# A change to a kernel

A Trainium2 kernel in Tile. Each change is traced through the code before it is run; then its result is given, and at the end why.

## The inputs

From the reference program:

~~~python
kernel_name = 'mk_gnn_resnorm_d4_gnn_r32_a3ec62'
~~~

The reference program's inputs, by name, type and shape:

~~~text
x: float32 [3125, 128]
src: int32 [100000]
dst: int32 [100000]
edge_attr_3: float32 [100000, 3]
edge_type_500: int32 [100000]
edge_type_8: int32 [100000]
node_type_4: int32 [3125]
L0_gnn_z: float32 [500, 64]
L0_gnn_Wc_w: float32 [192, 128]
L0_gnn_P_w: float32 [320, 128]
L0_gnn_y_w: float32 [128, 8]
L0_gnn_residual_weight: float32 [1]
L1_gnn_W1: float32 [128, 128]
L1_gnn_b1: float32 [128]
L1_gnn_W2: float32 [128, 128]
L1_gnn_b2: float32 [128]
L2_gnn_Wq: float32 [128, 128]
L2_gnn_Wk: float32 [128, 128]
L2_gnn_Wv: float32 [128, 128]
L2_gnn_We: float32 [3, 4]
L2_gnn_Wo: float32 [128, 128]
L2_gnn_bo: float32 [128]
L2_gnn_Wm: float32 [256, 128]
L2_gnn_bm: float32 [128]
L3_gnn_W_Q: float32 [4, 128, 128]
L3_gnn_W_K: float32 [4, 128, 128]
L3_gnn_W_V: float32 [4, 128, 128]
L3_gnn_W_edge: float32 [8, 128, 128]
L3_gnn_mu: float32 [8]
~~~

## The kernel

This version passes the check below. Parts that the changes do not touch are left out, as marked.

~~~python
from contextlib import ExitStack
import concourse.bass as bass
import concourse.tile as tile
from concourse import mybir
from concourse.masks import make_identity
from concourse._compat import with_exitstack
F32 = mybir.dt.float32
F16 = mybir.dt.float16
BF16 = mybir.dt.bfloat16
I32 = mybir.dt.int32
AF = mybir.ActivationFunctionType
OP = mybir.AluOpType
AX = mybir.AxisListType
PSUM = bass.MemoryType.PSUM
DRAM = bass.MemoryType.DRAM
P = 128
N = 3125
NT = 25
NP = NT * P
E = 100000
EC = 784
# ... lines 22 to 24 left out
W = 8
D = 128
# ... lines 27 to 29 left out
NET = 8
H = 8
R = 64
# ... lines 33 to 36 left out
CAP = [57, 42, 40, 39, 38, 37, 36, 35, 35, 34, 33, 33, 32, 31, 31, 30, 30, 29, 28, 28, 27, 26, 25, 24, 21]
assert len(CAP) == NT
OFF = [sum(CAP[:t]) for t in range(NT + 1)]
NS = OFF[NT]
PW = 6
ETAIL = 128
assert max(CAP) <= ETAIL and W <= ETAIL
FAR = float(1 << 20)
LOW = -1e30
NEG = -3e38
NB = [3] * 3 + [2] * (NT - 4) + [1]
CW = 512
# ... lines 49 to 51 left out
def chunks(t):
    return [(s, min(W, CAP[t] - s)) for s in range(0, CAP[t], W)]
def segments(t):
    cs = chunks(t)
    n = -(-len(cs) // 3)
    runs = [cs[i * len(cs) // n:(i + 1) * len(cs) // n] for i in range(n)]
    return [(run[0][0], sum(run[-1]), run) for run in runs]
def runs(t):
    n = (3 * CAP[t] + 2 * W) // (4 * W)
    k, part = CAP[t] // W, CAP[t] % W
    rest = [part] * (part > 0) + [W] * (k - n)
# ... lines 63 to 65 left out
        mult = (i + 1) * n // k > i * n // k
# ... lines 67 to 72 left out
def tile_gnn(ctx, tc, a, out):
    nc = tc.nc
    V, A, G, T = nc.vector, nc.scalar, nc.gpsimd, nc.tensor
    const = ctx.enter_context(tc.tile_pool(name="const", bufs=1))
    dram = ctx.enter_context(tc.tile_pool(name="dram", bufs=1, space=DRAM))
    late = ctx.enter_context(tc.tile_pool(name="late", bufs=1))
    early = ExitStack()
    slots = early.enter_context(tc.tile_pool(name="slots", bufs=1))
    def indirect(ap):
        return bass.IndirectOffsetOnAxis(ap=ap, axis=0)
    def gather(dst, table, idx, **kw):
        return G.indirect_dma_start(out=dst, out_offset=None, in_=table, in_offset=indirect(idx), **kw)
    def scatter(table, idx, src, **kw):
        return G.indirect_dma_start(out=table, out_offset=indirect(idx), in_=src, in_offset=None, **kw)
    def unordered(group, inst, reason):
        tc.declare_no_dep(inst.ins, group=group, reason=reason)
        tc.add_to_no_dep_group(group, inst.ins)
# ... lines 90 to 104 left out
    before = const.tile([P, SUP * P], BF16, name="before")
# ... lines 106 to 122 left out
    real = const.tile([P, 1], F32, name="real")
    V.tensor_scalar(real, rowid, float(N - (NT - 1) * P), None, op0=OP.is_lt)
    def load_edges(dst, src, fill=None):
# ... lines 126 to 131 left out
        def __init__(self, nm, key, kp, kw, ps):
            digit = kp.tile([P, EC], I32, name="digit")
            V.tensor_scalar(digit, key, 127, None, op0=OP.bitwise_and)
            self.lo = kp.tile([P, EC], BF16, name="lo")
            V.tensor_copy(self.lo, digit)
            digit2 = kp.tile([P, EC], I32, name="digit2")
            V.tensor_scalar(digit2, key, 7, None, op0=OP.arith_shift_right)
            hi = kp.tile([P, EC], BF16, name="hi")
            V.tensor_copy(hi, digit2)
            self.mid = kp.tile([P, EC], F32, name="mid")
            V.tensor_scalar(self.mid, key, float(-KMID), None, op0=OP.add)
            self.mid16 = kp.tile([P, EC], F16, name="mid16")
            V.tensor_copy(self.mid16, self.mid)
            self.ohhi = kp.tile([P, EC // CH, HB, CH], BF16, name="ohhi")
            hist = ps.tile([P, HB], F32, name="hist")
            for i in range(EC // CH):
                cols = slice(i * CH, (i + 1) * CH)
                V.tensor_tensor(self.ohhi[:, i], hi[:, cols].unsqueeze(1).to_broadcast([P, HB, CH]),
                                each_of[:, :HB, :], op=OP.is_equal)
                oh = kw.tile([P, P, CH], BF16, name="ohlo_a")
                V.tensor_tensor(oh, self.lo[:, cols].unsqueeze(1).to_broadcast([P, P, CH]), each_of, op=OP.is_equal)
                for j in range(CH):
                    T.matmul(hist, oh[:, :, j], self.ohhi[:, i, :, j], start=(i + j == 0),
                             stop=(i * CH + j == EC - 1))
            self.deg = kp.tile([P, NT], F32, name="deg")
            V.tensor_copy(self.deg, hist[:, :NT])
# ... lines 158 to 209 left out
    def edge_table(key, unsorted, payload, between):
        table = dram.tile([E + ETAIL, PW], I32, name="edge_table")
        keep = const.tile([P, NT, 4], F32, name="order_sb_d")
        with tc.tile_pool(name="key_d", bufs=1) as kp, tc.tile_pool(name="kw_d", bufs=3) as kw, \
                tc.tile_pool(name="kps_d", bufs=1, space=PSUM) as ps:
# ... lines 215 to 231 left out
            run = kp.tile([P, NT + 1, P], BF16, name="run")
# ... lines 233 to 241 left out
            total = kp.tile([P, P], F32, name="total")
# ... lines 243 to 251 left out
                at = kw.tile([P, 4, P], F32, name="at")
# ... lines 253 to 279 left out
                put = kw.tile([P, NT, 4], F32, name="put")
# ... lines 281 to 310 left out
    V.tensor_scalar(yw8, yw, 0.8, None, op0=OP.mult)
# ... lines 312 to 315 left out
        V.tensor_scalar(yw2, yw, 0.2, None, op0=OP.mult)
        for src, dst in ((w0[:, D:2 * D], w0[:, 3 * D:3 * D + H]), (w0[:, :D], w0[:, 3 * D + H:]),
                         (zw[:, :D], zw[:, 2 * D:])):
# ... lines 319 to 325 left out
        def table(src, n, width, w, dst, parts=None):
            for r in range(0, dst.shape[0], P):
                k = min(P, n - r)
                xt = tp.tile([P, width], F32, name=f"xt{width}")
                if k < P:
                    G.memset(xt, 0.0)
                nc.sync.dma_start(xt[:k], src[r:r + k])
                xps = ps.tile([P, P], F32, name="xps", tag="ohT_ps")
                T.transpose(xps[:width], xt, ident)
                xT = tp.tile([P, P], F32, name="xT")
                A.activation(xT[:width], xps[:width], AF.Copy)
                hps = ps.tile([P, HC], F32, name="hps", tag="look", bufs=2)
                T.matmul(hps, xT[:width], w, start=True, stop=True)
                h = tp.tile([P, HC + R], F32, name="h")
                A.activation(h[:, :HC], hps, AF.Copy)
                if parts is not None:
                    V.tensor_copy(h[:, HC:], xt)
                    rest = tp.tile([P, R], F32, name="rest")
                    for i in range(3):
                        p = parts[:, r // P, i * R:(i + 1) * R]
                        V.tensor_copy(p, xt if i == 0 else rest)
                        if i < 2:
                            V.tensor_sub(rest, xt if i == 0 else rest, p)
                nc.sync.dma_start(dst[r:r + P], h[:, :dst.shape[1]])
        table(a["L0_gnn_z"], NREL, R, zw[:R], z_tab, zq)
        table(a["x"], N, D, w0[:, D:D + HC], h_tab)
    with tc.tile_pool(name="edges", bufs=1) as ep:
        each_of = ep.tile([P, P, CH], BF16, name="each_of")
        V.tensor_copy(each_of, digits.unsqueeze(2).to_broadcast([P, P, CH]))
        dst = ep.tile([P, EC + 1], I32, name="dst")
# ... lines 356 to 359 left out
                nc.sync.dma_start(dst[p0:p1, EC:], bass.AP(a["dst"].tensor, a["dst"].offset + (p0 + 1) * EC,
                                                           [[EC, p1 - p0], [1, 1]]))
# ... lines 362 to 388 left out
        with tc.tile_pool(name="fallp", bufs=1, space=PSUM) as ps:
# ... lines 390 to 393 left out
        with tc.tile_pool(name="tab", bufs=3) as tp:
            edge_tab, order_d = edge_table(dst[:, :EC], unsorted, pay, lambda ps: tables(tp, ps))
    class Order:
        def __init__(self, nm, rec):
            self.node = late.tile([P, NT], I32, name=f"node_{nm}")
            V.tensor_copy(self.node, rec[:, :, 0])
            self.start = late.tile([P, NT], F32, name=f"start_{nm}")
            V.tensor_copy(self.start, rec[:, :, 1])
            self.deg = late.tile([P, NT], F32, name=f"deg_{nm}")
            V.tensor_copy(self.deg, rec[:, :, 2])
            self.type = late.tile([P, NT], F32, name=f"type_{nm}")
            V.tensor_copy(self.type, rec[:, :, 3])
            deg1 = late.tile([P, NT], F32, name=f"deg1_{nm}")
            V.tensor_scalar(deg1, self.deg, 1.0, None, op0=OP.max)
            self.rdeg = late.tile([P, NT], F32, name=f"rdeg_{nm}")
            V.reciprocal(self.rdeg, deg1)
        def ids(self, t):
            return self.node[:, t:t + 1]
    od = Order("d", order_d)
# ... lines 413 to 418 left out
    with tc.tile_pool(name="overp", bufs=1, space=PSUM) as ps:
# ... lines 420 to 423 left out
        V.tensor_scalar(rounds, rounds0, 3, None, op0=OP.arith_shift_right)
    mask = late.tile([P, NS], F32, name="mask")
    rel = slots.tile([P, NS], I32, name="rel")
    srcx = late.tile([P, NS], I32, name="srcx")
    srclo = slots.tile([P, NS], F32, name="srclo")
    srchi = slots.tile([P, NS], BF16, name="srchi")
    pay_tab = dram.tile([P, NS * PW], I32, name="pay_tab")
    rel_tab = dram.tile([-(-NS // P) * P, P], F16, name="rel_tab")
    with tc.tile_pool(name="srcp", bufs=1) as sp, tc.tile_pool(name="srcq", bufs=2, space=PSUM) as ps:
        pay_sb = sp.tile([P, NS, PW], I32, name="pay_sb")
# ... lines 434 to 442 left out
            live = sp.tile([P, max(CAP)], F32, name="live", bufs=2)
# ... lines 444 to 449 left out
        V.tensor_scalar(rel, rel, float(PADREL), None, op0=OP.add)
        V.tensor_scalar(srcs, srcs, float(NP), None, op0=OP.add)
        digit = sp.tile([P, NS], I32, name="digit")
        V.tensor_scalar(digit, srcs, 127, None, op0=OP.bitwise_and)
        V.tensor_scalar(srclo, digit, 1.0, None, op0=OP.add)
        V.tensor_scalar(digit, srcs, 7, None, op0=OP.arith_shift_right)
# ... lines 456 to 479 left out
    def count_up(pool, ps):
        up = ps.tile([P, P, 2], BF16, name="c_up")
        of = up.rearrange("p d s -> p (d s)")
        ri = pool.tile([P, 1], I32, name="c_ri")
        V.tensor_copy(ri, rowid)
        V.tensor_scalar(ri, ri, 1, None, op0=OP.arith_shift_right)
# ... lines 486 to 492 left out
    def one_hots(to, nums, n, up, of=P):
# ... lines 494 to 498 left out
    def counts(t, cp, ps, up):
# ... lines 500 to 508 left out
        V.tensor_tensor_scan(inc, oh, oh, 0.0, op0=OP.add, op1=OP.max)
# ... lines 510 to 535 left out
        for s0 in range(0, n, SG):
# ... lines 537 to 556 left out
        for c in range(NCW):
# ... lines 558 to 560 left out
            for j0 in range(0, w // P, SG // nb):
                tiles = range(j0, min(w // P, j0 + SG // nb))
                e0, n2 = nb * (CW // P * c + j0), nb * len(tiles)
# ... lines 564 to 582 left out
    def behind(pool, body):
        cur = pool.tile([P, NT], F32, name="cur", bufs=1)
        V.tensor_add(cur, od.start, caps)
        left = pool.tile([P, NT], F32, name="left", bufs=1)
        V.tensor_sub(left, od.deg, caps)
        trips = nc.values_load(rounds, min_val=0, max_val=E)
        with tc.For_i(0, trips, 1):
            live = pool.tile([P, NT], F32, name="live")
# ... lines 591 to 595 left out
            for t in range(NT):
                pl = pool.tile([P, W, PW], I32, name="pl")
                gather(pl.rearrange("p s w -> p (s w)"), edge_tab, rowi[:, t:t + 1])
                mk = pool.tile([P, W], F32, name="mk")
                V.tensor_scalar(mk, slotid[:, :W], left[:, t:t + 1], NEG, op0=OP.is_ge, op1=OP.mult)
                on = pool.tile([P, W], F32, name="on")
                V.tensor_scalar(on, slotid[:, :W], left[:, t:t + 1], None, op0=OP.is_lt)
                rl = pool.tile([P, W], I32, name="rl")
                V.scalar_tensor_tensor(rl, pl[:, :, 1], float(-PADREL), on, op0=OP.add, op1=OP.mult)
                V.tensor_scalar(rl, rl, float(PADREL), None, op0=OP.add)
                body(t, pl, mk, rl)
            V.tensor_scalar(cur, cur, float(W), None, op0=OP.add)
            V.tensor_scalar(left, left, float(-W), None, op0=OP.add)
    def softmax(pool, lg, n, heads, m, l, ex=None):
        corr, rest = weights(pool, lg, n, heads, m, l, ex)
        rest()
        return corr
    def weights(pool, lg, n, heads, m, l, ex=None):
        ex = lg if ex is None else ex
        mx = pool.tile([P, heads], F32, name="mx")
        V.tensor_reduce(mx, lg.rearrange("p s h -> p h s"), AX.X, OP.max)
        mn = pool.tile([P, heads], F32, name="mn")
        V.tensor_max(mn, m, mx)
        corr = pool.tile([P, heads], F32, name="corr")
        V.tensor_sub(corr, m, mn)
        V.tensor_sub(lg, lg, mn.unsqueeze(1).to_broadcast([P, n, heads]))
        A.activation(ex, lg, AF.Exp)
        A.activation(corr, corr, AF.Exp)
        def rest():
            V.tensor_copy(m, mn)
            sm = pool.tile([P, heads], F32, name="sm")
            V.tensor_reduce(sm, ex.rearrange("p s h -> p h s"), AX.X, OP.add)
            V.tensor_mul(l, l, corr)
            V.tensor_add(l, l, sm)
        return corr, rest
# ... lines 631 to 648 stand in the diff
        xT = pool.tile([P, P], F32, name=name)
        A.activation(xT, tp, AF.Copy)
        return xT
    def layernorm(pool, dst, y, t):
        st = pool.tile([P, 6], F32, name="bn_st")
        V.bn_stats(st, y)
        mv = pool.tile([P, 2], F32, name="bn_mv")
        V.bn_aggr(mv, st)
        sd = pool.tile([P, 1], F32, name="bn_sd")
        V.tensor_scalar(sd, mv[:, 1:2], 1e-5, None, op0=OP.add)
        A.activation(sd, sd, AF.Sqrt)
        rs = pool.tile([P, 1], F32, name="bn_rs")
        V.reciprocal(rs, sd)
        if t == NT - 1:
            V.tensor_mul(rs, rs, real)
        V.tensor_scalar(dst, y, mv[:, 0:1], rs, op0=OP.subtract, op1=OP.mult)
    def row_of(pool, v, n, name):
        t = pool.tile([P, n], F32, name=name)
        nc.sync.dma_start(t, v.rearrange("(o n) -> o n", o=1).to_broadcast([P, n]))
        return t
    def put(table, o, t, rows):
        unordered(f"rows_{table.name}", scatter(table, o.ids(t), rows), "nodes differ")
    x1_tab = dram.tile([NP, D], F32, name="x1_tab")
    xq_tab = dram.tile([NP, 2 * D], F32, name="xq_tab")
    kv_tab = dram.tile([NP, 2 * D], F32, name="kv_tab")
# ... lines 674 to 676 left out
    with tc.tile_pool(name="l0", bufs=2) as wp, tc.tile_pool(name="l0s", bufs=1) as sp, \
            tc.tile_pool(name="l0p", bufs=2, space=PSUM) as ps, tc.tile_pool(name="l0q", bufs=1, space=PSUM) as ps1, \
            tc.tile_pool(name="cnt", bufs=1) as cp:
        w1T = transposed(sp, ps1, load(sp, a["L1_gnn_W1"], "w1"), "w1T", "misc")
        rw = row_of(sp, a["L0_gnn_residual_weight"], 1, "rw")
        m = sp.tile([P, NT, H], F32, name="m")
        V.memset(m, LOW)
# ... lines 684 to 726 left out
        def halved(v, n, last=None):
# ... lines 728 to 736 left out
        def gathered(hq, idx, rl, n, za, lg_ps, g=None):
# ... lines 738 to 802 left out
        def spread(ac, hs, ex, n):
            val = hs[:, :n, D:2 * D]
# ... lines 805 to 808 left out
        def behind0(t, pl, mk, rl):
            _, hq = prologue(t, own(t))
            ac, za, az = sums_of(t)
            lg_ps = ps1.tile([P, max(CAP), H], F32, name="lg")
            hs = gathered(hq, lambda s: pl[:, s, 0:1], rl, W, za, lg_ps)
            lg = masked(lg_ps, [(0, W, hs)], W, mk)
            corr = softmax(wp, lg[:, :W], W, H, m[:, t, :], l[:, t, :])
# ... lines 816 to 823 left out
        steps = all_counts()
        n_steps = sum(4 + -(-CAP[t] // SG) + NCW for t in range(NT))
        done = 0.0
        def close(t, x, hw, ac, za, zbT):
# ... lines 828 to 852 left out
            rl = wp.tile([P, H], F32, name="rcl")
            V.reciprocal(rl, l[:, t, :])
            V.tensor_mul(mf[:, 1:, :], mf[:, 1:, :], rl.unsqueeze(1).to_broadcast([P, 2, H]))
            def heads(ap):
# ... lines 857 to 877 left out
            rest = wp.tile([P, D], F32, name="rest")
# ... lines 879 to 886 left out
        def pay_some(parts):
            for _ in range(-(-len(owed) // parts) if owed else 0):
                owed.pop(0)()
        for t in range(NT):
            n = CAP[t]
# ... lines 892 to 894 left out
            ac, za, _ = sums_of(t)
            lg_ps = ps1.tile([P, max(CAP), H], F32, name="lg")
            zbT = wp.tile([P, P], F32, name="zbT")
            unset = True
            for run in runs(t):
                hss = []
                for i, (s0, w, mult) in enumerate(run):
                    o = OFF[t] + s0
                    if s0 + w == n and t + 1 < NT:
                        ahead = x_next, prologue(t + 1, x_next)
                    if mult:
                        hs = multiplied(hq, o, w, zbT, unset, lg_ps[:, s0:s0 + w], g)
                        unset = False
                    else:
                        hs = gathered(hq, lambda s: srcx[:, o + s:o + s + 1], rel[:, o:o + w], w, za,
                                      lg_ps[:, s0:s0 + w], g)
                    g += -(-w // 4)
                    hss.append((s0 - run[0][0], w, hs))
                    pay_some(len(run) - i if len(runs(t)) > 1 else max(1, len(run) - 1 - i))
                    done += n_steps * w / NS
                    while done > 0:
                        next(steps, None)
                        done -= 1
                s0, s1 = run[0][0], sum(run[-1][:2])
                with tc.high_priority(offset=AHEAD):
                    lg = masked(lg_ps[:, s0:s1], hss, s1 - s0, mask[:, OFF[t] + s0:OFF[t] + s1])
                    corr, rest = weights(wp, lg[:, :s1 - s0], s1 - s0, H, m[:, t, :], l[:, t, :])
                    faded(ac, corr, H)
                    rest()
                for q, w, hs in hss:
# ... lines 925 to 930 stand in the diff
        more = sp.tile([P, 1], F32, name="more")
        V.tensor_reduce(more, crowd, AX.X, OP.max)
        V.tensor_scalar(more, more, 0.0, None, op0=OP.is_gt)
        roundf = sp.tile([1, 1], F32, name="roundf")
        V.tensor_copy(roundf, rounds)
        generali = sp.tile([1, 1], I32, name="generali")
        V.tensor_add(generali, more[0:1, :], roundf)
        general = nc.values_load(generali, min_val=0, max_val=E)
        rows = sp.tile([1, 1], I32, name="rows")
        sums = sp.tile([P, NP], F32, name="sums")
        G.memset(sums, 0.0)
        with tc.If(general > 0):
            with tc.tile_pool(name="l1g", bufs=1) as gp, tc.tile_pool(name="l1gp", bufs=1, space=PSUM) as ps:
# ... lines 944 to 948 left out
                V.tensor_reduce(mostd, od.deg, AX.X, OP.max)
                T.transpose(mostp, mostd.to_broadcast([P, P]), ident)
                mosti = gp.tile([1, 1], I32, name="mosti")
                V.tensor_reduce(mosti, mostp[0:1, :], AX.X, OP.max)
                V.tensor_scalar(mosti, mosti, float(W - 1), None, op0=OP.add)
                V.tensor_scalar(rows, mosti, 3, None, op0=OP.arith_shift_right)
                trips = nc.values_load(rows, min_val=0, max_val=E)
                yg = [ps.tile([P, CW], F32, name=f"yg{c}") for c in range(NCW)]
                for t in range(NT):
# ... lines 958 to 960 left out
                    V.tensor_copy(cur, od.start[:, t:t + 1])
                    left = gp.tile([P, 1], F32, name="left")
                    V.tensor_copy(left, od.deg[:, t:t + 1])
                    with tc.For_i(0, trips, 1):
# ... lines 965 to 970 left out
                        pl = gp.tile([P, W, PW], I32, name="pl")
                        gather(pl.rearrange("p s w -> p (s w)"), edge_tab, rowi)
                        on = gp.tile([P, W], F32, name="on")
                        V.tensor_scalar(on, slotid[:, :W], left, None, op0=OP.is_lt)
                        at = gp.tile([P, W], F32, name="at")
# ... lines 976 to 980 left out
                        V.tensor_scalar(left, left, float(-W), None, op0=OP.add)
# ... lines 982 to 995 left out
        ps1 = ctx1.enter_context(tc.tile_pool(name="l1p", bufs=1, space=PSUM))
# ... lines 997 to 999 left out
        b2 = row_of(sp, a["L1_gnn_b2"], D, "b2")
        wqkv2 = sp.tile([P, 3 * D], F32, name="wqkv2")
        for i, k in enumerate("qkv"):
            nc.sync.dma_start(wqkv2[:, i * D:(i + 1) * D], a[f"L2_gnn_W{k}"])
        deg1 = sp.tile([P, NT], F32, name="deg1")
        V.tensor_scalar(deg1, outdeg, 1.0, None, op0=OP.max)
        rdeg1 = sp.tile([P, NT], F32, name="rdeg1")
        V.reciprocal(rdeg1, deg1)
        dT_ps = ps1.tile([NT, P], F32, name="dT_ps", tag="tp")
        T.transpose(dT_ps, deg1, ident)
        dT = sp.tile([NT, P], F32, name="dT")
        V.tensor_copy(dT, dT_ps)
        degrow = sp.tile([1, NP], F32, name="degrow")
# ... lines 1013 to 1018 stand in the diff
            nc.sync.dma_start(cs[:, :, :w], c_tab[c * P:(c + 1) * P].rearrange("p (t w) -> p t w", w=CW)[:, :, :w])
            y_ps = ps1.tile([P, CW], F32, name="y_ps", bufs=2)
            T.matmul(y_ps[:, :w], b1, degrow[:, c * CW:c * CW + w], start=True, stop=False)
            for t in range(NT):
# ... lines 1023 to 1026 left out
            A.activation(hT[:, :w], hT[:, :w], AF.Relu)
            for i in range(w // P):
# ... lines 1029 to 1033 left out
                V.scalar_tensor_tensor(y, o_ps, rdeg1[:, j:j + 1], xn[:, j, :], op0=OP.mult, op1=OP.add)
                xq = wp.tile([P, 2 * D], F32, name="xq")
                layernorm(wp, xq[:, :D], y, j)
                x2T = transposed(wp, ps1, xq[:, :D], "x2T")
                p_ps = ps1.tile([P, 3 * D], F32, name="p_ps", bufs=2)
                T.matmul(p_ps, x2T, wqkv2, start=True, stop=True)
                V.tensor_copy(xq[:, D:], p_ps[:, :D])
                kv = wp.tile([P, 2 * D], F32, name="kv")
# ... lines 1042 to 1091 stand in the diff
        nc.sync.dma_start(bo, a["L2_gnn_bo"].rearrange("(p o) -> p o", o=1))
        wm = sp.tile([P, 2, D], F32, name="wm")
        nc.sync.dma_start(wm, a["L2_gnn_Wm"].rearrange("(k p) o -> p k o", p=P))
        bm = row_of(sp, a["L2_gnn_bm"], D, "bm")
        NTY = 4
        wqkv = sp.tile([P, NTY, 3 * D], F32, name="wqkv")
        for i, k in enumerate("QKV"):
# ... lines 1099 to 1101 left out
        mu = row_of(sp, a["L3_gnn_mu"], NET, "mu")
        V.tensor_scalar(mu, mu, D ** -0.5, None, op0=OP.mult)
        is_t = sp.tile([P, NTY, NT], F32, name="is_t")
        for k in range(NTY):
            V.tensor_scalar(is_t[:, k, :], od.type, float(k), None, op0=OP.is_equal)
        def closing(t, scale):
            an = wp.tile([P, D], F32, name="an")
            V.tensor_tensor(an.rearrange("p (h d) -> p h d", h=H2),
                            accb[:, t, :].rearrange("p (h d) -> p h d", h=H2),
                            scale.unsqueeze(2).to_broadcast([P, H2, D // H2]), op=OP.mult)
            aT = transposed(wp, ps1, an, "aT")
            o_ps = ps1.tile([P, P], F32, name="o_ps", tag="dense")
            T.matmul(o_ps, wo, aT, start=True, stop=True)
            oT = wp.tile([P, P], F32, name="oT")
            A.activation(oT, o_ps, AF.Identity, bias=bo)
            xT = transposed(wp, ps1, xb[:, t, :], "xT")
# ... lines 1118 to 1179 stand in the diff
        few = sp.tile([P, NT, H2], F32, name="few")
        V.scalar_tensor_tensor(few, l, 1e-12, has2, op0=OP.is_lt, op1=OP.mult)
        few1 = sp.tile([P, 1], F32, name="few1")
        V.tensor_reduce(few1, few, AX.XY, OP.add)
        few_ps = ps1.tile([1, 1], F32, name="few_ps", tag="tp")
        T.matmul(few_ps, few1, ones[:, :1], start=True, stop=True)
        fewi = sp.tile([1, 1], I32, name="fewi")
        V.tensor_copy(fewi, few_ps)
        again = nc.values_load(fewi, min_val=0, max_val=NP * H2)
        with tc.If(again > 0):
            V.tensor_scalar(l, l, 1e-12, None, op0=OP.max)
# ... lines 1191 to 1254 stand in the diff
    from concourse.bass_utils import run_bass_kernel_spmd
    nc = bacc.Bacc("TRN2", target_bir_lowering=False, num_devices=1)
    arrays, aps = {}, {}
    for name, v in inputs.items():
# ... lines 1259 to 1261 left out
    out = nc.dram_tensor("out", (N, D), F32, kind="ExternalOutput").ap()
# ... lines 1263 to 1265 left out
~~~

## The check

Each version is built for the chip and then run in the instruction-level simulator with its race detector on. The run must end, and the outputs must be finite and agree with the reference within bounds. A version can fail by a data race, a semaphore race, a deadlock, NaN or inf, wrong values, a read of memory that it has not written, or a refusal by the build. The simulator fills memory that was never written with NaN and refuses most reads of bytes that still belong to an earlier tile. Tile gives a tile its slot at its first write; tiles of one tag take their slots in the order in which the code first writes them, while other ready work may be reordered; a deadlock over slots is found when the kernel is built.

## Change 1, to the kernel above

~~~diff
--- before.py
+++ after.py
@@ -631,18 +631,6 @@
     def faded(acc, corr, heads):
         acch = acc.rearrange("p (h d) -> p h d", h=heads)
         V.tensor_mul(acch, acch, corr.unsqueeze(2).to_broadcast([P, heads, D // heads]))
-    def weigh(pool, acc, val, ex, n, heads):
-        msg = pool.tile([P, W, D], F32, name="msg")
-        V.tensor_tensor(msg[:, :n, :].rearrange("p s (h d) -> p s h d", h=heads),
-                        val.rearrange("p s (h d) -> p s h d", h=heads),
-                        ex.unsqueeze(3).to_broadcast([P, n, heads, D // heads]), op=OP.mult)
-        u = pool.tile([P, D], F32, name="u", bufs=1)
-        V.tensor_reduce(u, msg[:, :n, :].rearrange("p s d -> p d s"), AX.X, OP.add)
-        V.tensor_add(acc, acc, u)
-    def query(ps, q):
-        qp = ps.tile([P, D], F32, name="qp", bufs=2)
-        A.activation(qp, q, AF.Copy)
-        return qp
     def transposed(pool, ps, x, name, tag="tp"):
         tp = ps.tile([P, P], F32, name="tp", tag=tag)
         T.transpose(tp, x, ident)
@@ -925,6 +913,12 @@
                     owed.append(lambda ac=ac, hs=hs, lg=lg, q=q, w=w: spread(ac, hs, lg[:, q:q + w], w))
             owed.append(lambda t=t, x=x, hw=hw, ac=ac, za=za, zbT=zbT: close(t, x, hw, ac, za, zbT))
         pay_some(1)
+    early.close()
+    H2 = 4
+    mid = ctx.enter_context(tc.tile_pool(name="mid", bufs=1))
+    bias = mid.tile([P, NS, H2], F32, name="bias")
+    idx3 = mid.tile([P, NS], I32, name="idx3")
+    we = row_of(mid, a["L2_gnn_We"].rearrange("k h -> (k h)"), 3 * H2, "we")
     with ExitStack() as ctx1, tc.tile_pool(name="l1", bufs=2) as wp, tc.tile_pool(name="l1s", bufs=1) as sp:
         u1 = sp.tile([P, NT, 3, D], BF16, name="u1")
         nc.sync.dma_start(u1, u_tab.rearrange("p (t k d) -> p t k d", t=NT, k=3))
@@ -1013,6 +1007,15 @@
         nc.sync.dma_start(degrow, dT)
         xn = sp.tile([P, NT, D], F32, name="xn")
         nc.sync.dma_start(xn, x1_tab.rearrange("(t p) d -> p t d", p=P))
+        with tc.tile_pool(name="l1pay", bufs=1) as pp:
+            pays = pp.tile([P, NS, PW], I32, name="pays")
+            nc.sync.dma_start(pays.rearrange("p s w -> p (s w)"), pay_tab)
+            V.tensor_copy(idx3, pays[:, :, 2])
+            for h in range(H2):
+                for k in range(3):
+                    V.scalar_tensor_tensor(bias[:, :, h], pays.bitcast(F32)[:, :, 3 + k],
+                                           we[:, k * H2 + h:k * H2 + h + 1], mask if k == 0 else bias[:, :, h],
+                                           op0=OP.mult, op1=OP.add)
         for c in range(NCW):
             w = min(CW, NP - c * CW)
             cs = wp.tile([P, NT, CW], BF16, name="cs")
@@ -1042,50 +1045,167 @@
                 A.activation(kv, p_ps[:, D:], AF.Copy)
                 nc.sync.dma_start(kv_tab[j * P:(j + 1) * P], kv)
                 nc.sync.dma_start(xq_tab[j * P:(j + 1) * P], xq)
-    early.close()
-    H2 = 4
     big = ctx.enter_context(tc.tile_pool(name="big", bufs=1))
     xqb = big.tile([P, NT, 2 * D], F32, name="xqb")
     xb, qb = xqb[:, :, :D], xqb[:, :, D:]
     accb = big.tile([P, NT, D], F32, name="accb")
-    pay_sb = big.tile([P, NS, PW], I32, name="pay_sb")
-    nc.sync.dma_start(pay_sb.rearrange("p s w -> p (s w)"), pay_tab)
+    eps = big.tile([P, 1], F32, name="eps")
+    V.memset(eps, 1e-5)
+    def query(ps, q, scale):
+        qp = ps.tile([P, D], F32, name="qp", bufs=2)
+        A.activation(qp, q, AF.Copy, scale=scale)
+        return qp
+    def keyed(kv, qp, n):
+        k = kv[:, :n, :D]
+        V.tensor_mul(k, k, qp.unsqueeze(1).to_broadcast([P, n, D]))
+    def scored(kv, n, heads, lg):
+        V.tensor_reduce(lg, kv[:, :n, :D].rearrange("p s (h d) -> p s h d", h=heads), AX.X, OP.add)
+    def weighed(kv, n, heads, ex):
+        v = kv[:, :n, D:].rearrange("p s (h d) -> p s h d", h=heads)
+        V.tensor_tensor(v, v, ex.unsqueeze(3).to_broadcast([P, n, heads, D // heads]), op=OP.mult)
+    def summed(pool, kv, n):
+        u = pool.tile([P, D], F32, name="u", bufs=3)
+        V.tensor_reduce(u, kv[:, :n, D:].rearrange("p s d -> p d s"), AX.X, OP.add)
+        return u
+    def least(pool, lg, heads):
+        mx = pool.tile([P, heads], F32, name="mx")
+        V.tensor_reduce(mx, lg.rearrange("p s h -> p h s"), AX.X, OP.min)
+        return mx
+    def merged(pool, lg, n, heads, m, l, ex):
+        mx = least(pool, lg, heads)
+        mn = pool.tile([P, heads], F32, name="mn")
+        V.tensor_tensor(mn, m, mx, op=OP.min)
+        corr = pool.tile([P, heads], F32, name="corr")
+        V.tensor_sub(corr, mn, m)
+        V.tensor_sub(lg, lg, mn.unsqueeze(1).to_broadcast([P, n, heads]))
+        A.activation(ex, lg, AF.Exp, scale=-1.0)
+        A.activation(corr, corr, AF.Exp)
+        V.tensor_copy(m, mn)
+        sm = pool.tile([P, heads], F32, name="sm")
+        V.tensor_reduce(sm, ex.rearrange("p s h -> p h s"), AX.X, OP.add)
+        V.tensor_mul(l, l, corr)
+        V.tensor_add(l, l, sm)
+        return corr
+    def normed(pool, dst, y, t):
+        st = pool.tile([P, 6], F32, name="bn_st")
+        V.bn_stats(st, y)
+        yield 0
+        mv = pool.tile([P, 2], F32, name="bn_mv")
+        V.bn_aggr(mv, st)
+        sd = pool.tile([P, 1], F32, name="bn_sd")
+        A.activation(sd, mv[:, 1:2], AF.Sqrt, bias=eps)
+        yield 1
+        rs = pool.tile([P, 1], F32, name="bn_rs")
+        V.reciprocal(rs, sd)
+        yield 0
+        if t == NT - 1:
+            V.tensor_mul(rs, rs, real)
+            yield 0
+        V.tensor_scalar(dst, y, mv[:, 0:1], rs, op0=OP.subtract, op1=OP.mult)
+    class Lanes:
+        def __init__(self):
+            self.now, self.lanes = 0, {k: [] for k in LANES}
+        def add(self, lane, steps, wait=0):
+            self.lanes[lane].append([steps, self.now + wait])
+        def busy(self):
+            return any(self.lanes.values())
+        def slot(self):
+            self.now += 1
+            for lane in self.lanes.values():
+                if lane and self.now > lane[0][1]:
+                    wait = next(lane[0][0], None)
+                    if wait is None:
+                        lane.pop(0)
+                    else:
+                        lane[0][1] = self.now + wait
+    class Group:
+        def __init__(self, k, t, run, lg):
+            self.k, self.t, self.run, self.lg = k, t, run, lg
+            self.s0, self.s1 = run[0][0], sum(run[-1])
+            self.n, self.o = self.s1 - self.s0, OFF[t] + self.s0
+            self.kvs, self.open, self.left = [], True, len(run)
+    def passes(pool, heads, groups, rows, chain, faded_in, added, finished):
+        lanes, ready = Lanes(), []
+        def opened(g, ex):
+            for (c0, w), kv in zip(g.run, g.kvs):
+                ready.append((g, kv, w, ex[:, c0 - g.s0:c0 - g.s0 + w]))
+        def older(g):
+            return any(r[0].k < g.k - 1 for r in ready)
+        def add_up(g, u, first):
+            added(g, u, first)
+            g.left -= 1
+            if not g.left and g.last:
+                while g.open:
+                    yield 0
+                finished(lanes, g.t)
+            yield 0
+        def beat(key=None, score=None):
+            part = ready.pop(0) if ready else None
+            if key:
+                key()
+                lanes.slot()
+            if part:
+                g, kv, w, ex = part
+                first = g.left == len(g.run)
+                weighed(kv, w, heads, ex)
+                if first:
+                    faded_in(g)
+                lanes.slot()
+            if score:
+                score()
+                lanes.slot()
+            if part:
+                u = summed(pool, kv, w)
+                lanes.add("sum", add_up(g, u, first), 1)
+            if part or not key:
+                lanes.slot()
+        for g in groups:
+            for c0, w in g.run:
+                kv, qp = rows(g, c0, w)
+                g.kvs.append(kv)
+                beat(lambda: keyed(kv, qp, w), lambda: scored(kv, w, heads, g.lg[:, c0 - g.s0:c0 - g.s0 + w]))
+            lanes.add("chain", chain(g, opened, older))
+        while lanes.busy() or ready:
+            beat()
+        return lanes
+    LANES = ("sum", "chain", "close", "table", "put")
+    ORDERED = {mybir.EngineType.DVE, mybir.EngineType.Activation}
     with tc.tile_pool(name="l2", bufs=2) as wp, tc.tile_pool(name="l2s", bufs=1) as sp, \
             tc.tile_pool(name="l2p", bufs=1, space=PSUM) as ps1:
-        we = row_of(sp, a["L2_gnn_We"].rearrange("k h -> (k h)"), 3 * H2, "we")
         weT = we.rearrange("p (k h) -> p h k", k=3)
         m = sp.tile([P, NT, H2], F32, name="m")
-        V.memset(m, LOW)
+        V.memset(m, -LOW)
+        ml = sp.tile([P, NT, H2], F32, name="ml")
         l = sp.tile([P, NT, H2], F32, name="l")
         V.memset(l, 0.0)
         V.memset(accb, 0.0)
         for t in range(NT):
             gather(xqb[:, t, :], xq_tab, od.ids(t))
-        def rows2(qp, pl, n, lg):
-            kv = wp.tile([P, W, 2 * D], F32, name="kv", bufs=8)
+        def rows2(idx, n):
+            kv = wp.tile([P, W, 2 * D], F32, name="kv", bufs=10)
             for s in range(n):
-                gather(kv[:, s, :], kv_tab, pl[:, s, 0:1])
-            qk = wp.tile([P, W, D], F32, name="qk")
-            V.tensor_mul(qk[:, :n], kv[:, :n, :D], qp.unsqueeze(1).to_broadcast([P, n, D]))
-            V.tensor_reduce(lg, qk[:, :n].rearrange("p s (h d) -> p s h d", h=H2), AX.X, OP.add)
+                gather(kv[:, s, :], kv_tab, idx(s))
             return kv
-        def biased(pl, n, lg, mk):
-            eb = wp.tile([P, 5 * W, H2, 3], F32, name="eb")
-            V.tensor_tensor(eb[:, :n], pl.bitcast(F32)[:, :, 3:6].unsqueeze(2).to_broadcast([P, n, H2, 3]),
-                            weT.unsqueeze(1).to_broadcast([P, n, H2, 3]), op=OP.mult)
-            bias = wp.tile([P, max(CAP), H2], F32, name="bias")
-            V.tensor_reduce(bias[:, :n], eb[:, :n], AX.X, OP.add)
-            V.scalar_tensor_tensor(lg, lg, (D // H2) ** -0.5, bias[:, :n], op0=OP.mult, op1=OP.add)
-            V.scalar_tensor_tensor(lg, lg, 0.2, lg, op0=OP.mult, op1=OP.max)
-            V.tensor_add(lg, lg, mk.unsqueeze(2).to_broadcast([P, n, H2]))
+        def query2(t):
+            return query(ps1, qb[:, t, :], -(D // H2) ** -0.5)
         def behind2(t, pl, mk, rl):
-            lg = wp.tile([P, max(CAP), H2], F32, name="lg")
-            kv = rows2(query(ps1, qb[:, t, :]), pl, W, lg[:, :W])
-            biased(pl, W, lg[:, :W], mk)
-            ex = ps1.tile([P, max(CAP), H2], F32, name="ex")
-            corr = softmax(wp, lg[:, :W], W, H2, m[:, t, :], l[:, t, :], ex[:, :W])
+            kv = rows2(lambda s: pl[:, s, 0:1], W)
+            lg = wp.tile([P, 3 * W, H2], F32, name="lg", bufs=3)[:, :W]
+            keyed(kv, query2(t), W)
+            scored(kv, W, H2, lg)
+            eb = sp.tile([P, W, H2, 3], F32, name="eb")
+            V.tensor_tensor(eb, pl.bitcast(F32)[:, :, 3:6].unsqueeze(2).to_broadcast([P, W, H2, 3]),
+                            weT.unsqueeze(1).to_broadcast([P, W, H2, 3]), op=OP.mult)
+            ebs = sp.tile([P, W, H2], F32, name="ebs")
+            V.tensor_reduce(ebs, eb, AX.X, OP.add)
+            V.tensor_add(ebs, ebs, mk.unsqueeze(2).to_broadcast([P, W, H2]))
+            V.tensor_sub(lg, lg, ebs)
+            V.scalar_tensor_tensor(lg, lg, 0.2, lg, op0=OP.mult, op1=OP.min)
+            ex = ps1.tile([P, 3 * W, H2], F32, name="ex", bufs=2)[:, :W]
+            corr = merged(wp, lg, W, H2, m[:, t, :], l[:, t, :], ex)
             faded(accb[:, t, :], corr, H2)
-            weigh(wp, accb[:, t, :], kv[:, :, D:], ex[:, :W], W, H2)
+            weighed(kv, W, H2, ex)
+            V.tensor_add(accb[:, t, :], accb[:, t, :], summed(wp, kv, W))
         behind(wp, behind2)
         wo = load(sp, a["L2_gnn_Wo"], "wo")
         bo = sp.tile([P, 1], F32, name="bo")
@@ -1118,62 +1238,126 @@
             h_ps = ps1.tile([P, D], F32, name="h_ps", tag="dense")
             T.matmul(h_ps, xT, wm[:, 0, :], start=True, stop=False)
             T.matmul(h_ps, oT, wm[:, 1, :], start=False, stop=True)
+            yield 2
             y = wp.tile([P, D], F32, name="y")
             V.tensor_add(y, h_ps, bm)
+            yield 0
             V.scalar_tensor_tensor(y, y, 0.0, xb[:, t, :], op0=OP.max, op1=OP.add)
-            layernorm(wp, xb[:, t, :], y, t)
-        def table3(t):
-            of = wp.tile([P, NTY, P], F32, name="of", bufs=1)
+            yield 0
+            yield from normed(wp, xb[:, t, :], y, t)
+        def masks(t):
+            of = wp.tile([P, NTY, P], F32, name="of")
             for k in range(NTY):
                 V.tensor_scalar(of[:, k, :], ident, is_t[:, k, t:t + 1], None, op0=OP.mult)
-            xk_ps = ps1.tile([P, NTY, P], F32, name="xk_ps", tag="dense")
+                yield 0
+            return of
+        def table3(t, of, out_rows):
+            xk_ps = ps1.tile([P, NTY, P], F32, name="xk_ps", tag="t3", bufs=2)
             T.matmul(xk_ps, xb[:, t, :], of, start=True, stop=True)
+            yield 0
             xkT = wp.tile([P, NTY, P], F32, name="xkT", bufs=1)
             A.activation(xkT, xk_ps, AF.Copy)
-            p_ps = ps1.tile([P, 3 * D], F32, name="p_ps")
+            p_ps = ps1.tile([P, 3 * D], F32, name="p_ps", tag="t3", bufs=2)
             for k in range(NTY):
                 T.matmul(p_ps, xkT[:, k, :], wqkv[:, k, :], start=(k == 0), stop=(k == NTY - 1))
+            yield 1
             qkv = wp.tile([P, 3 * D], F32, name="qkv")
             A.activation(qkv, p_ps, AF.Copy)
-            V.tensor_copy(qb[:, t, :], qkv[:, :D])
             kT = transposed(wp, ps1, qkv[:, D:2 * D], "kT")
             rows = wp.tile([P, NET, 2 * D], F32, name="rows")
+            es = []
             for e0 in range(0, NET, 4):
-                e_ps = ps1.tile([P, 4, D], F32, name="e_ps", bufs=2)
+                e_ps = ps1.tile([P, 4, D], F32, name="e_ps", tag="t3", bufs=2)
                 T.matmul(e_ps, kT, wed[:, e0:e0 + 4, :], start=True, stop=True)
-                V.tensor_mul(rows[:, e0:e0 + 4, :D], e_ps, mu[:, e0:e0 + 4].unsqueeze(2).to_broadcast([P, 4, D]))
+                es.append(e_ps)
             A.activation(rows[:, :, D:], qkv[:, 2 * D:].unsqueeze(1).to_broadcast([P, NET, D]), AF.Copy)
+            V.tensor_copy(qb[:, t, :], qkv[:, :D])
+            yield 1
+            for i, e_ps in enumerate(es):
+                V.tensor_mul(rows[:, 4 * i:4 * i + 4, :D], e_ps,
+                             mu[:, 4 * i:4 * i + 4].unsqueeze(2).to_broadcast([P, 4, D]))
+                yield 0
+            out_rows(t, rows)
+        def put3(t, rows):
             put(ktv_tab, od, t, rows.rearrange("p e f -> p (e f)"))
-        for t in range(NT):
-            qp = query(ps1, qb[:, t, :])
-            for s0, s1, run in segments(t):
-                lg = wp.tile([P, max(CAP), H2], F32, name="lg")
-                parts = []
-                for c0, w in run:
-                    o = OFF[t] + c0
-                    parts.append(rows2(qp, pay_sb[:, o:o + w], w, lg[:, c0 - s0:c0 - s0 + w]))
-                n, o = s1 - s0, OFF[t] + s0
-                biased(pay_sb[:, o:o + n], n, lg[:, :n], mask[:, o:o + n])
-                ex = ps1.tile([P, max(CAP), H2], F32, name="ex")
-                corr, rest = weights(wp, lg[:, :n], n, H2, m[:, t, :], l[:, t, :], ex[:, :n])
-                faded(accb[:, t, :], corr, H2)
-                for (c0, w), kv in zip(run, parts):
-                    weigh(wp, accb[:, t, :], kv[:, :w, D:], ex[:, c0 - s0:c0 - s0 + w], w, H2)
-                rest()
-            rl = wp.tile([P, H2], F32, name="rl")
-            V.tensor_scalar(rl, l[:, t, :], 1e-12, None, op0=OP.max)
-            V.reciprocal(rl, rl)
-            closing(t, rl)
-            table3(t)
+            yield 0
+        def chain2(g, opened, older):
+            n, t = g.n, g.t
+            lg = g.lg[:, :n]
+            V.tensor_sub(lg, lg, bias[:, g.o:g.o + n])
+            yield 0
+            V.scalar_tensor_tensor(lg, lg, 0.2, lg, op0=OP.mult, op1=OP.min)
+            yield 0
+            mx = least(wp, lg, H2)
+            yield 0
+            mn = ml[:, t, :] if g.last else wp.tile([P, H2], F32, name="mn")
+            V.tensor_tensor(mn, tops[t], mx, op=OP.min)
+            yield 0
+            corr = wp.tile([P, H2], F32, name="corr3", bufs=3)
+            V.tensor_sub(corr, mn, tops[t])
+            tops[t] = mn
+            yield 0
+            while older(g):
+                yield 0
+            V.tensor_sub(lg, lg, mn.unsqueeze(1).to_broadcast([P, n, H2]))
+            ex = ps1.tile([P, 3 * W, H2], F32, name="ex", bufs=2)[:, :n]
+            A.activation(corr, corr, AF.Exp)
+            A.activation(ex, lg, AF.Exp, scale=-1.0)
+            yield 0
+            g.corr = corr
+            opened(g, ex)
+            yield 0
+            sm = wp.tile([P, H2], F32, name="sm")
+            V.tensor_reduce(sm, ex.rearrange("p s h -> p h s"), AX.X, OP.add)
+            yield 0
+            V.tensor_mul(l[:, t, :], l[:, t, :], corr)
+            yield 0
+            V.tensor_add(l[:, t, :], l[:, t, :], sm)
+            g.open = False
+        def fade2(g):
+            faded(accb[:, g.t, :], g.corr, H2)
+        def add2(g, u, first):
+            V.tensor_add(accb[:, g.t, :], accb[:, g.t, :], u)
+        def finished2(lanes, t):
+            def out_rows(t, rows):
+                lanes.add("put", put3(t, rows), 16)
+            def steps():
+                rl = wp.tile([P, H2], F32, name="rl")
+                V.tensor_scalar(rl, l[:, t, :], 1e-12, None, op0=OP.max)
+                yield 0
+                V.reciprocal(rl, rl)
+                yield 0
+                yield from closing(t, rl)
+                lanes.add("table", table())
+            def table():
+                of = yield from masks(t)
+                yield from table3(t, of, out_rows)
+            lanes.add("close", steps())
+        def groups2():
+            k = 0
+            for t in range(NT):
+                for s0, s1, run in segments(t):
+                    g = Group(k, t, run, wp.tile([P, 3 * W, H2], F32, name="lg", bufs=3))
+                    g.last = s1 == CAP[t]
+                    k += 1
+                    yield g
+        qps = {0: query2(0)}
+        tops = {t: m[:, t, :] for t in range(NT)}
+        def main2(g, c0, w):
+            kv = rows2(lambda s: srcx[:, OFF[g.t] + c0 + s:OFF[g.t] + c0 + s + 1], w)
+            if c0 == 0 and g.t + 1 < NT:
+                qps[g.t + 1] = query2(g.t + 1)
+            return kv, qps[g.t]
+        with tc.manual_schedule(engines=ORDERED):
+            passes(wp, H2, groups2(), main2, chain2, fade2, add2, finished2)
         mx = sp.tile([P, 1], F32, name="mx_all")
-        V.tensor_reduce(mx, m, AX.XY, OP.max)
+        V.tensor_reduce(mx, ml, AX.XY, OP.min)
         mt = ps1.tile([P, P], F32, name="tp")
         T.transpose(mt, mx.to_broadcast([P, P]), ident)
         top = sp.tile([P, 1], F32, name="top")
-        V.tensor_reduce(top, mt, AX.X, OP.max)
+        V.tensor_reduce(top, mt, AX.X, OP.min)
         f = sp.tile([P, NT, H2], F32, name="f")
-        V.tensor_scalar(f, m, top, None, op0=OP.subtract)
-        A.activation(f, f, AF.Exp)
+        A.activation(f, ml, AF.Exp, scale=-1.0, bias=top)
         has2 = sp.tile([P, NT, H2], F32, name="has2")
         V.tensor_scalar(has2, l, 0.0, None, op0=OP.is_gt)
         V.tensor_mul(l, l, f)
@@ -1191,64 +1375,99 @@
             rl2 = sp.tile([P, NT, H2], F32, name="rl2")
             V.reciprocal(rl2, l)
             V.tensor_mul(f, f, rl2)
+            def anew(t):
+                yield from closing(t, f[:, t, :])
+                of = yield from masks(t)
+                yield from table3(t, of, lambda t, rows: list(put3(t, rows)))
             for t in range(NT):
                 gather(xqb[:, t, :], xq_tab, od.ids(t))
-                closing(t, f[:, t, :])
-                table3(t)
+                for _ in anew(t):
+                    pass
     with tc.tile_pool(name="l3", bufs=2) as wp, tc.tile_pool(name="l3s", bufs=1) as sp, \
             tc.tile_pool(name="l3p", bufs=1, space=PSUM) as ps1:
         ktv = ktv_tab.rearrange("n (e f) -> (n e) f", e=NET)
         m = sp.tile([P, NT, 1], F32, name="m")
-        V.memset(m, -1e9)
+        V.memset(m, 1e9)
         l = sp.tile([P, NT, 1], F32, name="l")
         V.memset(l, 0.0)
         V.memset(accb, 0.0)
-        def rows3(qp, pl, n, lg):
-            kv = wp.tile([P, W, 2 * D], F32, name="kv", bufs=12)
+        def rows3(idx, n):
+            kv = wp.tile([P, W, 2 * D], F32, name="kv", bufs=14)
             for s in range(n):
-                gather(kv[:, s, :], ktv, pl[:, s, 2:3])
-            qk = wp.tile([P, W, D], F32, name="qk")
-            V.tensor_mul(qk[:, :n], kv[:, :n, :D], qp.unsqueeze(1).to_broadcast([P, n, D]))
-            V.tensor_reduce(lg, qk[:, :n], AX.X, OP.add)
+                gather(kv[:, s, :], ktv, idx(s))
             return kv
+        def query3(t):
+            return query(ps1, qb[:, t, :], -1.0)
         def behind3(t, pl, mk, rl):
-            lg = wp.tile([P, max(CAP), 1], F32, name="lg")
-            kv = rows3(query(ps1, qb[:, t, :]), pl, W, lg[:, :W, 0])
-            V.tensor_add(lg[:, :W, 0], lg[:, :W, 0], mk)
-            ex = ps1.tile([P, max(CAP), 1], F32, name="ex", bufs=2)
-            corr = softmax(wp, lg[:, :W], W, 1, m[:, t, :], l[:, t, :], ex[:, :W])
+            kv = rows3(lambda s: pl[:, s, 2:3], W)
+            lg = wp.tile([P, max(CAP), 1], F32, name="lg", bufs=3)[:, :W]
+            keyed(kv, query3(t), W)
+            scored(kv, W, 1, lg)
+            V.tensor_sub(lg[:, :, 0], lg[:, :, 0], mk)
+            ex = ps1.tile([P, max(CAP), 1], F32, name="ex", bufs=3)[:, :W]
+            corr = merged(wp, lg, W, 1, m[:, t, :], l[:, t, :], ex)
             faded(accb[:, t, :], corr, 1)
-            weigh(wp, accb[:, t, :], kv[:, :, D:], ex[:, :W], W, 1)
+            weighed(kv, W, 1, ex)
+            V.tensor_add(accb[:, t, :], accb[:, t, :], summed(wp, kv, W))
         behind(wp, behind3)
-        to_put = None
-        for t in range(NT):
-            n = CAP[t]
-            qp = query(ps1, qb[:, t, :])
-            lg = wp.tile([P, max(CAP), 1], F32, name="lg")
-            parts = []
-            for s0, w in chunks(t):
-                o = OFF[t] + s0
-                parts.append(rows3(qp, pay_sb[:, o:o + w], w, lg[:, s0:s0 + w, 0]))
-            V.tensor_add(lg[:, :n, 0], lg[:, :n, 0], mask[:, OFF[t]:OFF[t + 1]])
-            ex = ps1.tile([P, max(CAP), 1], F32, name="ex", bufs=2)
-            if to_put is not None:
-                unordered("out", scatter(out, od.ids(to_put[0]), to_put[1], bounds_check=N - 1, oob_is_err=False),
-                          "nodes differ")
-            corr, rest = weights(wp, lg[:, :n], n, 1, m[:, t, :], l[:, t, :], ex[:, :n])
-            faded(accb[:, t, :], corr, 1)
-            for (s0, w), kv in zip(chunks(t), parts):
-                weigh(wp, accb[:, t, :], kv[:, :w, D:], ex[:, s0:s0 + w], w, 1)
-            rest()
-            rl = wp.tile([P, 1], F32, name="rcl")
-            V.tensor_scalar(rl, l[:, t, :], 1e-10, None, op0=OP.add)
-            V.reciprocal(rl, rl)
-            y = wp.tile([P, D], F32, name="y")
-            V.scalar_tensor_tensor(y, accb[:, t, :], rl, xb[:, t, :], op0=OP.mult, op1=OP.add)
-            o = wp.tile([P, D], F32, name="o")
-            layernorm(wp, o, y, t)
-            to_put = t, o
-        unordered("out", scatter(out, od.ids(to_put[0]), to_put[1], bounds_check=N - 1, oob_is_err=False),
-                  "nodes differ")
+        def chain3(g, opened, older):
+            n, t = g.n, g.t
+            lg = g.lg[:, :n, 0]
+            V.tensor_sub(lg, lg, mask[:, g.o:g.o + n])
+            yield 0
+            mx = least(wp, g.lg[:, :n], 1)
+            yield 0
+            mn = wp.tile([P, 1], F32, name="mn")
+            V.tensor_tensor(mn, m[:, t, :], mx, op=OP.min)
+            yield 0
+            while older(g):
+                yield 0
+            ex = ps1.tile([P, max(CAP), 1], F32, name="ex", bufs=3)[:, :n]
+            corr = wp.tile([P, 1], F32, name="corr3", bufs=3)
+            sm = wp.tile([P, 1], F32, name="sm")
+            A.activation(ex[:, :, 0], lg, AF.Exp, scale=-1.0, bias=mn, accum_out=sm)
+            A.activation(corr, m[:, t, :], AF.Exp, scale=-1.0, bias=mn)
+            yield 0
+            g.corr = corr
+            opened(g, ex)
+            yield 0
+            V.scalar_tensor_tensor(l[:, t, :], l[:, t, :], corr, sm, op0=OP.mult, op1=OP.add)
+            yield 0
+            V.tensor_scalar(l[:, t, :], l[:, t, :], 1e-10, None, op0=OP.add)
+            yield 0
+            V.reciprocal(l[:, t, :], l[:, t, :])
+            g.open = False
+        def add3(g, u, first):
+            ac = accb[:, g.t, :]
+            if first:
+                V.scalar_tensor_tensor(ac, ac, g.corr, u, op0=OP.mult, op1=OP.add)
+            else:
+                V.tensor_add(ac, ac, u)
+        def put_out(t, o):
+            unordered("out", scatter(out, od.ids(t), o, bounds_check=N - 1, oob_is_err=False), "nodes differ")
+            yield 0
+        def finished3(lanes, t):
+            def steps():
+                y = wp.tile([P, D], F32, name="y")
+                V.scalar_tensor_tensor(y, accb[:, t, :], l[:, t, :], xb[:, t, :], op0=OP.mult, op1=OP.add)
+                yield 0
+                o = wp.tile([P, D], F32, name="o", bufs=4)
+                yield from normed(wp, o, y, t)
+                lanes.add("put", put_out(t, o), 20)
+            lanes.add("close", steps())
+        def groups3():
+            for t in range(NT):
+                g = Group(t, t, chunks(t), wp.tile([P, max(CAP), 1], F32, name="lg", bufs=3))
+                g.last = True
+                yield g
+        qps = {0: query3(0)}
+        def main3(g, c0, w):
+            kv = rows3(lambda s: idx3[:, OFF[g.t] + c0 + s:OFF[g.t] + c0 + s + 1], w)
+            if c0 == 0 and g.t + 1 < NT:
+                qps[g.t + 1] = query3(g.t + 1)
+            return kv, qps[g.t]
+        with tc.manual_schedule(engines=ORDERED):
+            passes(wp, 1, groups3(), main3, chain3, lambda g: None, add3, finished3)
 def kernel(**inputs):
     import numpy as np
     import concourse.bacc as bacc
~~~

### Trace

1. The diff in order.
 - `weigh` and `query` go from the shared helpers.
 - `early.close()` and `H2` move ahead of L1. A pool `mid` gets `bias` [P,NS,4], `idx3` [P,NS] and `we`.
 - L1 gains a pool `l1pay` with `pays` [P,NS,6], read from `pay_tab`, which fills `idx3` and `bias`.
 - `pay_sb` goes. `eps`, `keyed`, `scored`, `weighed`, `summed`, `merged`, `normed`, `Lanes`, `Group` and `passes` arrive.
 - L2: negated logits, `ml`, `kv` bufs 10, `lg` bufs 3 of [P,24,4], `ex` bufs 2 in PSUM, tag `t3` bufs 2, and `closing`/`table3` as generators. The main loop runs under `tc.manual_schedule(engines=ORDERED)` with DVE and Activation.
 - The global maximum becomes a minimum, and `anew` drives the rerun.
 - L3: `kv` bufs 14, `lg` bufs 3, `ex` bufs 3, `chain3`, `put_out`.

2. Who writes the moved data? `V.tensor_copy(idx3, pays[:, :, 2])` fills all 821 columns before `rows3` reads `idx3`. For each h, `bias[:, :, h]` starts at k=0 with `mask` as the addend, and k=1,2 add on. `eps` is set by `V.memset(eps, 1e-5)` before any Sqrt. `ml[:, t, :]` is written by the `g.last` group of each t, so the final reduce reads no unset column. Closed.

3. Sign check. `query2` scales by -(32)^-0.5, so lg is the negated score, and `lg - bias` negates score plus bias. `min(0.2x, x)` is the negation of the old `max(0.2y, y)`. The mask now goes through the leak: if a masked value is -3e38, it becomes about +6e37 after negation, far above the start value 1e30 of `m`, so exp gives 0. The correction factor `exp(mn - m)` matches a running minimum. No fault.

4. PSUM in L2: `qp` 2, `tp` 1, `ex` 2, `dense` 1, `t3` 2, which is 8 banks, exactly the count the Trainium skill gives in its PSUM page. In `table3`, `xk_ps` and `p_ps` are read by ACT before the two `e_ps` take their slots, and the `table` lane runs one table at a time. L3 uses 2+3. These fit.

5. SBUF: `kv` grows by 16 KiB to 80 KiB in L2, while `pay_sb` (821*24 = 19704 bytes), `qk`, `msg` and the large `eb` go; `mid` adds 13136 + 3284 bytes. Growth is small, and the full total rests partly on lines left out.

6. Slots against a fixed order. Under `manual_schedule` DVE keeps code order. A DVE write that needs a slot freed by a later DVE instruction can then never start. Among the tags at stake are `lg` (3 slots) and `kv` (10 slots). `lg` of group j is first written by `scored` in the first beat of group j, and needs the slot of group j-3. That slot's last accesses are in `chain2`: `V.tensor_sub(lg, lg, mn...)` on DVE and `A.activation(ex, lg, ...)`. Does the code always emit these first?

7. Rates. `chain2` takes ten `next` calls: sub, leak, min, mn, corr, the exp step (call 6), `opened` (call 7), sm, mul, and call 10, which ends and pops. The chain lane runs one generator, one call per `lanes.slot()`. A beat with a part gives 4 slots (key, weighed, score, end); a beat without one gives 2. `segments` gives chunk counts 2,3,3 for t=0, 3,3 for t=1, 2,3 for t=2..11 (CAP 40..33), 2,2 for t=12..22 (CAP 32..25), and 3 for the last two.

8. First trips. Beats 0,1 (group 0): 4 slots, no chain. Beats 2-4 run calls 1-6 of chain 0. Beat 5: call 7 opens two parts, then call 8. Beats 6,7 have parts: chain 0 ends, chain 1 reaches call 6. Beat 8 has none: chain 1 opens. Group 3's score in beat 8 needs `lg` 0, whose call 6 was in beat 4. Fine. Beats 9-13 finish chain 2 and bring chain 3 to call 8. Before beat 14, 7 of 14 chunks are summed, so `kv` with 10 slots holds.

9. Middle trips, t=2..11. Five beats with parts give 20 slots, exactly two chains. After the last beat of each t from t=2 the state repeats: the 2-chunk group's chain is at call 8, the 3-chunk chain is queued, and four parts are ready. `older` never holds a chain here, as the ready parts come from group k-1 or later. Stable.

10. From t=12 to t=22 each t has 4 beats, at most 16 slots, but its two chains need 20. Groups: t=11 holds 23,24; t=12 25,26; t=13 27,28; t=14 29,30; t=15 31,32; t=16 33,34. By beat, with (ready after) :
 - t=12: c23 9-10, c24 1-2 (3); c24 3-6 (2); c24 7-10 (4); c25 1-4 (3).
 - t=13: c25 5-8 (4); c25 9-10, c26 1-2 (3); c26 3-6 (2); c26 7-10 (3).
 - t=14: c27 1-4 (2); c27 5-8 (3); c27 9-10, c28 1-2 (2); c28 3-6 (1).
 - t=15: c28 7-10 (2); c29 1-4 (1); c29 5-8 (2); c29 9-10, c30 1-2 (1).
 - t=16, first beat: c30 calls 3 and 4, then the score of group 33, then calls 5 and 6.

11. Test of the `lg` condition there. Group 32's score (third beat of t=15) needs `lg` 29: call 6 of c29 is emitted in the slot just before `score()`, so it barely passes. Group 33's score needs the slot of `lg` 30, since 31 and 32 hold the other two. The sub and exp of chain 30 are call 6, emitted after that score. Could other lanes free the slot? No: only `chain2` reads `g.lg`. Could a part-free beat help? It gives fewer slots. So DVE stops at the score of group 33, and the instruction that frees its slot stands behind it on DVE.

12. Remaining places. L3's `lg` has whole-tile groups of 3 to 8 chunks against an eight-call chain, so that chain keeps up better. `put3` runs on the Pool queue, outside `ORDERED`. No earlier fault shows.

13. Weighing: nothing found in values, unset memory or banks comes before this. The slot cycle follows from `CAP`, `segments` and the slot counts, all printed, and does not depend on timing. It rests on `manual_schedule` keeping DVE in code order. The forecast is a deadlock over the `lg` slots at t=16 of L2, found when the kernel is built.

Verdict before the run: it deadlocks (chance of passing: 13 in 100).

### Result

The version deadlocked.

~~~text
DeadlockException: Deadlock detected!
Tile kv_45631 (needed by I-45634, InstDMACopy from kernel.py::84) is waiting for a slot of tag 'kv' (without tag= or offset=, a tile's tag is its name) of pool 'l2' (bufs=10); all of that tag's slots are held by kv_45123, kv_45172, kv_45212, kv_45281, kv_45339, kv_45386, kv_45430, kv_45491, kv_45551, kv_45591.
Tile lg_45490 (needed by I-45537, InstTensorReduce from kernel.py::1062) is waiting for a slot of tag 'lg' (without tag= or offset=, a tile's tag is its name) of pool 'l2' (bufs=3); all of that tag's slots are held by lg_45171, lg_45280, lg_45385.
If the tiles on a line above must be live at the same time, raise bufs= for their tag or give some of them another tag.
  line 1482, in kernel: with tile.TileContext(nc) as tc:
~~~

## Trying a fix

Step 11 found this fault: `lg_45490` is group 33's tile, needed by the reduce in `scored`, and `lg_45171`, `lg_45280` and `lg_45385` are groups 30 to 32. The line for `kv_45631` is a consequence: `summed` stands behind the stopped DVE. Progress, not one more slot, must be supplied.

~~~diff
--- before.py
+++ after.py
@@ -1126,6 +1126,7 @@
             self.kvs, self.open, self.left = [], True, len(run)
     def passes(pool, heads, groups, rows, chain, faded_in, added, finished):
-        lanes, ready = Lanes(), []
+        lanes, ready, exps = Lanes(), [], []
         def opened(g, ex):
+            exps.append(g)
             for (c0, w), kv in zip(g.run, g.kvs):
                 ready.append((g, kv, w, ex[:, c0 - g.s0:c0 - g.s0 + w]))
@@ -1161,4 +1162,6 @@
                 lanes.slot()
         for g in groups:
+            while g.k - 2 > len(exps):
+                beat()
             for c0, w in g.run:
                 kv, qp = rows(g, c0, w)
~~~

Before group k is keyed, beats without a key now run until chain k-3 has called `opened`, after its last reads of `lg`. In L2 this first adds a beat at t=15, and `kv` stays within ten. The wait ends, since such beats pop ready parts and advance the chain. Remaining risks are other slots under the fixed order, and values that the deadlock hid. Success is more likely than not. Chance of passing: 71 in 100.

The patched version passed the check.

The pass confirms that the order over `lg` was the fault and that no later one stops the check; the patched version was not run on a chip. The patch cures the fault and keeps the interleaving. The extra beats carry no key, and the wait is for `opened`, one call later than the exp that frees `lg`. L3 runs through the same loop in `passes`, so no other place needs mending.

## Why change 1 failed

Under `tc.manual_schedule(engines=ORDERED)` the DVE instructions keep their emitted order, so a DVE instruction that frees a tile's slot, or that the freeing instruction waits for, must be emitted before the first DVE write that reuses the slot. The rule is read from the code, and the message bears it out. In the kernel before the change `weights` followed its own scores at once in the code, so no later group's score was emitted before the reads that free an earlier `lg`, and without `manual_schedule` DVE was not held to the emitted order.

On a chip. The build stops while the instructions are being ordered, so no program exists and nothing reaches a chip.

The trace in hindsight. The forecast was right. Steps 10 and 11 decided it, on the ten calls and slot counts of step 7.

The result of the change settles the doubt of step 13, whether `manual_schedule` holds DVE to code order, which was a guess. Step 5's total rested on left-out lines, and the failed run did not settle L3 (step 12). The patched version passed the whole check, so with the patch neither stops it.

To carry over. When a change fixes an engine's order and interleaves a chain of steps with later groups, count the slots each group grants against the steps the chain needs, for the smallest groups in a row. Check that no instruction that frees a tile stands behind the first write that reuses its slot, either on the ordered engine itself or through what it waits for.
